# A change to a kernel

A Trainium2 kernel in raw Bass. Each change is traced through the code before it is run; then its result is given, and at the end why.

## The reference

~~~python
import numpy as np
import jax
import jax.numpy as jnp
def _softmax(x, axis=-1):
    return jax.nn.softmax(x, axis=axis)
def _gelu(x):
    return jax.nn.gelu(x, approximate=True)
def _silu(x):
    return jax.nn.silu(x)
def _sigmoid(x):
    return jax.nn.sigmoid(x)
def _layernorm(x, axis=-1, eps=1e-05):
    m = jnp.mean(x, axis=axis, keepdims=True)
    v = jnp.var(x, axis=axis, keepdims=True)
    return (x - m) / jnp.sqrt(v + eps)
def _scatter_add(tgt, idx, src, axis=0):
    return tgt.at[idx].add(src)
def _segment_sum(src, seg, n):
    return jax.ops.segment_sum(src, seg, n)
kernel_name = 'mk_rec_standalone_d1_rec_r8_17ae1a'
def setup_inputs(seed: int=0):
    np.random.seed(seed)
    _w = jnp.asarray
    def _rec_inputs():
        import jax
        import jax.numpy as jnp
        _rk = jax.random.key(seed)
        r_x = -0.000104943 + 0.999951 * jax.random.normal(jax.random.fold_in(_rk, 1), (1024, 24, 1024), jnp.float32)
        return r_x
    r_x = _rec_inputs()
    def _L0_rec_setup():
        import jax, jax.numpy as jnp
        import numpy as np
        B = 1024
        T = 24
        S = 1024
        key = jax.random.key(seed)
        k1, k2, k3, k4, k5 = jax.random.split(key, 5)
        x = jax.random.normal(k1, (B, T, S), dtype=jnp.float32)
        W1 = jax.random.normal(k2, (S, T), dtype=jnp.float32) * (1.0 / np.sqrt(T))
        b1 = jax.random.normal(k3, (S,), dtype=jnp.float32) * 0.01
        W2 = jax.random.normal(k4, (S, S), dtype=jnp.float32) * (1.0 / np.sqrt(S))
        b2 = jax.random.normal(k5, (S,), dtype=jnp.float32) * 0.01
        return {'x': x, 'W1': W1, 'b1': b1, 'W2': W2, 'b2': b2}
    _L0_rec_all = _L0_rec_setup()
    _L0_rec_in = {k: v for k, v in _L0_rec_all.items() if k in ('W1', 'b1', 'W2', 'b2')}
    del _L0_rec_all
    return {'r_x': r_x, 'L0_rec_W1': _L0_rec_in['W1'], 'L0_rec_b1': _L0_rec_in['b1'], 'L0_rec_W2': _L0_rec_in['W2'], 'L0_rec_b2': _L0_rec_in['b2']}
def reference(r_x, L0_rec_W1, L0_rec_b1, L0_rec_W2, L0_rec_b2):
    import jax
    import jax.numpy as jnp
    def _L0_rec_ref(x, W1, b1, W2, b2):
        import jax, jax.numpy as jnp
        import numpy as np
        B = 1024
        T = 24
        S = 1024
        h = jax.nn.sigmoid(jnp.einsum('bts,st->bs', x, W1) + b1)
        return h @ W2.T + b2
    y = _L0_rec_ref(r_x, L0_rec_W1, L0_rec_b1, L0_rec_W2, L0_rec_b2)
    return y
_drawn_inputs = setup_inputs
def setup_inputs(seed=0):
    import zlib
    import numpy as np
    out = dict(_drawn_inputs(seed))
    spreads = {}
    factors = {'L0_rec_b1': 8.0, 'L0_rec_b2': 3.149}
    for name, (base, spread) in spreads.items():
        noise = np.random.default_rng([zlib.crc32(name.encode()), seed]).standard_normal(out[name].shape)
        drawn = base * np.exp(spread * noise) if base else spread * noise
        out[name] = jnp.asarray(drawn.astype(out[name].dtype))
    for name, factor in factors.items():
        out[name] = (out[name] * factor).astype(out[name].dtype)
    return out
~~~

## The kernel

This version passes the check below. Lines that stand in the diff are not repeated here, as marked.

~~~python
from contextlib import ExitStack
import concourse.bass as bass
from concourse import mybir
F32 = mybir.dt.float32
F32R = mybir.dt.float32r
ALU = mybir.AluOpType
# ... lines 7 to 405 stand in the diff
    import concourse.bacc as bacc
    from concourse.bass_utils import run_bass_kernel_spmd as run
    nc = bacc.Bacc("TRN2", target_bir_lowering=False, num_devices=1)
    arrays, args = {}, []
    for name in _INS:
        a = np.ascontiguousarray(inputs[name])
        arrays[f"in_{name}"] = a
        args.append(nc.dram_tensor(f"in_{name}", a.shape, mybir.dt.from_np(a.dtype), kind="ExternalInput").ap())
    rows, cols = inputs["r_x"].shape[0], inputs["L0_rec_W2"].shape[0]
    args.append(nc.dram_tensor("out_y", (rows, cols), F32, kind="ExternalOutput").ap())
    rec_kernel(nc, *args)
    r = run(nc, [arrays], core_ids=[0])
    return r.results[0]["out_y"]
~~~

## The check

Each version is built for the chip and then run in the instruction-level simulator with its race detector on. The run must end, and the outputs must be finite and agree with the reference within bounds. A version can fail by a data race, a semaphore race, a deadlock, NaN or inf, wrong values, a read of memory that it has not written, or a refusal by the build. The simulator fills memory that was never written with NaN and refuses most reads of bytes that still belong to an earlier tile. The race detector takes semaphore waits and drains, with what follows from them, as order. Queue order serves between TensorE's matmuls and transposes, except in the row-tile case below; on another engine it does not order a compute instruction's write after an earlier compute instruction's read, whatever the distance. It also counts as data races, when nothing orders them, two engines on one PSUM bank and 32-partition quadrant, reads included; two matmuls from different row tiles of one tiling mode into one bank and quadrant; and two Pool instructions in which different Q7 cores both read or both write the same 16 partitions, the cores being counted from each operand's start partition. A wait on an engine's compute instruction covers its earlier compute instructions. Most reads of SBUF or PSUM bytes last written under another tensor's name are refused, padding included.

## Change 1, to the kernel above

~~~diff
--- before.py
+++ after.py
@@ -7,399 +7,413 @@
 ACT = mybir.ActivationFunctionType
 P = 128
 BANK = 512
+STAGES = (
+    (0, 0, 4, (3, 10, 14, 18)),
+    (0, 4, 4, (1, 6, 11, 16)),
+    (1, 0, 3, (1, 6, 11, 16)),
+    (1, 3, 3, (1, 6, 11, 16)),
+    (1, 6, 2, (1, 6, 11, 16)),
+)
+NK = 4
 def rec_kernel(nc, x, W1, b1, W2, b2, out):
     B, T, S = x.shape
     O = W2.shape[0]
     JT = BANK // P
-    GROUPS = B // BANK
-    CW = 2
     SC = S // P
-    QB = SC // CW
-    BLOCKS = GROUPS * QB
-    LAST = BLOCKS - 1
-    APART = QB + 1
-    SLOTS = 8
-    RING = 4
-    TURNS = SLOTS // RING
-    TS = T // SLOTS
-    UPS = TS * CW
-    UNITS = SLOTS * UPS
-    XBANKS = 6
     OH = O // BANK
     OUTS = JT * OH
-    EARLY = 5
-    OPEN = 8 - XBANKS
-    STAGES = 4
-    YS = JT
-    W2_AT, W2_EVERY = 2 * UPS, 2
-    H_AT, H_EVERY = XBANKS + 4, 5
-    CHUNK_AT = 40
-    assert B % BANK == 0 and T % SLOTS == 0 and S % (CW * P) == 0 and O == OH * BANK and OH == 2
-    assert UNITS % XBANKS == 0 and SLOTS % RING == 0 and GROUPS == 2 and APART <= LAST and CW == 2
-    assert W2_AT + W2_EVERY * OH * SC <= UNITS - 2 and H_AT + H_EVERY * (OUTS - 1) < UNITS - CW
+    NS = len(STAGES)
+    LAST = NS - 1
+    CMAX = 4
+    RING = 6
+    NATS = 2
+    XBANKS = 6
+    assert (B, T, S, O) == (2 * BANK, 24, 1024, 1024) and OUTS == 8
+    chunks = [s[2] for s in STAGES]
+    units, plain = [], []
+    for g, c0, n, pooled in STAGES:
+        ts = [t for t in range(T) if t not in pooled]
+        order = [("x", t, c) for t in ts[:-2] for c in range(n)]
+        order += [("n", 0, c) for c in range(n)]
+        order += [("x", t, c) for t in ts[-2:] for c in range(n)]
+        units.append(order)
+        plain.append(ts)
+    first_unit = [sum(len(o) for o in units[:i]) for i in range(NS)]
+    UNITS = sum(len(o) for o in units)
+    first_h = [sum(chunks[:i]) for i in range(NS)]
+    item_of, item_end = {}, []
+    for i in range(NS):
+        for t in plain[i]:
+            item_of[i, t] = len(item_end)
+            item_end.append(first_unit[i] + units[i].index(("x", t, chunks[i] - 1)))
+    def chunk_end(i, c):
+        return first_unit[i] + max(v for v, (_, _, cc) in enumerate(units[i]) if cc == c) + 1
     x_v = x.rearrange("(g j p) t s -> g p j t s", p=P, j=JT)
     out_v = out.rearrange("(g j p) o -> g p j o", p=P, j=JT)
     w2_v = W2.rearrange("(h j p) s -> h p j s", p=P, j=JT)
-    b2_v = b2.rearrange("(a o) -> a o", a=1)
     with ExitStack() as ctx:
         def sb(name, shape, dt=F32):
             return ctx.enter_context(nc.sbuf_tensor(name, shape, dt))
         def sem(name):
             return ctx.enter_context(nc.semaphore(name))
-        ring = sb("ring", [P, RING, JT, TS * CW * P])
+        ring = sb("ring", [P, RING, JT, BANK])
+        nat = sb("nat", [P, NATS, JT, BANK])
+        nsum = sb("nsum", [P, JT, BANK])
         w_hi = sb("w_hi", [P, SC, O], F32R)
         w_lo = sb("w_lo", [P, SC, O], F32R)
-        y = sb("y", [P, GROUPS * JT, O])
-        b2row = sb("b2row", [1, O])
+        y = sb("y", [P, JT, O])
+        acc = sb("acc", [P, CMAX, BANK])
+        h = sb("h", [P, CMAX, BANK])
+        h_hi = sb("h_hi", [P, CMAX, BANK], F32R)
+        h_lo = sb("h_lo", [P, CMAX, BANK], F32R)
+        w1all = sb("w1all", [P, NK, S])
         b2all = sb("b2all", [P, O])
-        ones = sb("ones", [1, P])
-        acc = sb("acc", [P, CW, BANK])
-        acc_odd = sb("acc_odd", [P, BANK])
-        h = sb("h", [P, CW, BANK])
-        h_hi = sb("h_hi", [P, CW, BANK], F32R)
-        h_lo = sb("h_lo", [P, CW, BANK], F32R)
-        stage = sb("stage", [P, STAGES, BANK])
         w1 = sb("w1", [P, SC * T])
         b1row = sb("b1row", [SC, P])
         b1col = sb("b1col", [P, SC])
         ident = sb("ident", [P, P])
-        bank = [ctx.enter_context(nc.psum_tensor(f"bank{n}", [P, BANK], F32)) for n in range(8)]
-        x_loaded = [[sem(f"x_loaded{r}_{q}") for q in range(TS)] for r in range(RING)]
-        w2_loaded = [sem(f"w2_loaded{n}") for n in range(OH)]
+        xbank = [ctx.enter_context(nc.psum_tensor(f"xbank{n}", [P, BANK], F32)) for n in range(XBANKS)]
+        pbank = [ctx.enter_context(nc.psum_tensor(f"pbank{n}", [P, BANK], F32)) for n in range(2)]
+        x_loaded = [sem(f"x_loaded{n}") for n in range(RING)]
+        nat_loaded = [sem(f"nat_loaded{n}") for n in range(NATS)]
+        w2_loaded = [sem(f"w2_loaded{n}") for n in range(3)]
         w1_loaded = sem("w1_loaded")
         b1_loaded = sem("b1_loaded")
         b2_loaded = sem("b2_loaded")
         ident_zeroed = sem("ident_zeroed")
         ident_ready = sem("ident_ready")
-        ones_ready = sem("ones_ready")
-        b1_turned = sem("b1_turned")
-        b1_ready = sem("b1_ready")
-        b2_spread = sem("b2_spread")
-        b2_ready = sem("b2_ready")
+        set_turned = sem("set_turned")
+        set_kept = sem("set_kept")
         w2_turned = sem("w2_turned")
         w_hi_ready = sem("w_hi_ready")
         w_lo_ready = sem("w_lo_ready")
         unit_turned = sem("unit_turned")
         unit_added = sem("unit_added")
-        merged = sem("merged")
+        nat_weighed = sem("nat_weighed")
+        nat_freed = sem("nat_freed")
+        nsum_ready = sem("nsum_ready")
         h_ready = sem("h_ready")
         h_hi_ready = sem("h_hi_ready")
         h_lo_ready = sem("h_lo_ready")
         tail_hi = sem("tail_hi")
         tail_lo = sem("tail_lo")
         out_summed = sem("out_summed")
-        out_staged = sem("out_staged")
-        y_written = sem("y_written")
-        y_started = sem("y_started")
+        part_kept = sem("part_kept")
+        b2_added = sem("b2_added")
+        y_added = sem("y_added")
         y_final = sem("y_final")
         group_stored = sem("group_stored")
         stored = sem("stored")
         block = ctx.enter_context(nc.Block())
-        def unit_of(apart, r, k):
-            if apart:
-                c, rc = divmod(r, SLOTS // CW)
-                return rc * UPS + k, c, k * P
-            t, c = divmod(k, CW)
-            return r * TS + t, c, (t * CW + c) * P
-        def chunk_seq(g):
-            return APART * OUTS + (g - APART * CW) * OUTS
         def out_half(n):
-            j, oh = divmod(n % OUTS, OH)
+            j, oh = divmod(n, OH)
             return j, slice(oh * BANK, (oh + 1) * BANK)
-        STAGED = chunk_seq(BLOCKS * CW - 1) - OPEN
-        def tail_bank(n):
-            return bank[XBANKS + n] if n < OPEN else bank[n - OPEN]
+        def w2_raw(n):
+            if n == 0:
+                return [y[:, j, :] for j in range(JT)]
+            both = (h[:, :, :], nat[:, 1, :, :])
+            return [both[j // 2][:, 2 * (j % 2):2 * (j % 2) + 2, :].rearrange("p a b -> p (a b)") for j in range(JT)]
+        def product_steps(i):
+            return OUTS * 3 * chunks[i - 1]
+        def steps_due(i, v):
+            lead, rest = 10, 3
+            span = len(units[i]) - lead - rest
+            return max(0, min(product_steps(i), -(-(v - lead + 1) * product_steps(i) // span)))
+        def outs_due(i, v):
+            return steps_due(i, v) // (3 * chunks[i - 1])
+        W2_FROM, W2_EVERY = 16, 3
+        SETS = {4 + q: q for q in range(1 + NK)}
+        SETS.update({65 + 2 * q: 1 + NK + q for q in range(NK)})
         @block.sync
         def _(sp):
-            def load(i, r, apart=False):
-                w = P if apart else CW * P
-                for k in range(TS * CW * P // w):
-                    t, c, col = unit_of(apart, r, k * (w // P))
-                    src = x_v[i // QB, :, :, t, bass.ds(((i % QB) * CW + c) * P, w)]
-                    sp.dma_start(ring[:, r % RING, :, col:col + w], src).then_inc(x_loaded[r % RING][col // (CW * P)], 16)
-            for r in range(SLOTS):
-                if r >= RING:
-                    sp.wait_ge(unit_turned, (r - RING + 1) * UPS)
-                load(0, r)
-                if r in (1, 3):
-                    n = r // 2
-                    sp.dma_start(y[:, n * JT:(n + 1) * JT, :], w2_v[n]).then_inc(w2_loaded[n], 16)
-            with sp.Fori(1, APART) as i:
-                for r in range(SLOTS):
-                    sp.wait_ge(unit_turned, (i * SLOTS + r - RING + 1) * UPS)
-                    load(i, r)
-            for i in range(APART, BLOCKS):
-                for r in range(SLOTS):
-                    sp.wait_ge(unit_turned, (i * SLOTS + r - RING + 1) * UPS)
-                    load(i, r, apart=True)
+            done = [0] * NS
+            m = 0
+            for i, (g, c0, n, pooled) in enumerate(STAGES):
+                cols = slice(c0 * P, (c0 + n) * P)
+                for t in range(T):
+                    if t in pooled:
+                        if m == 1:
+                            sp.wait_ge(w2_turned, SC)
+                        if m >= NATS:
+                            sp.wait_ge(nat_freed, m - NATS + 1)
+                        sp.dma_start(nat[:, m % NATS, :, :n * P], x_v[g, :, :, t, cols]).then_inc(nat_loaded[m % NATS], 16)
+                        m += 1
+                    else:
+                        q = item_of[i, t]
+                        if q >= RING:
+                            sp.wait_ge(unit_turned, item_end[q - RING] + 1)
+                        sp.dma_start(ring[:, q % RING, :, :n * P], x_v[g, :, :, t, cols]).then_inc(x_loaded[q % RING], 16)
+                    if i == 0 and t == 1:
+                        sp.dma_start(h[:, :, :].rearrange("p (j a) b -> p j (a b)", j=2), w2_v[1][:, 0:2, :]).then_inc(w2_loaded[1], 16)
+                        sp.dma_start(nat[:, 1, :, :].rearrange("p (j a) b -> p j (a b)", j=2), w2_v[1][:, 2:4, :]).then_inc(w2_loaded[2], 16)
+                    if i == 0 and t == 4:
+                        sp.dma_start(y[:, :, :], w2_v[0]).then_inc(w2_loaded[0], 16)
             for n in range(OUTS):
                 j, cols = out_half(n)
                 sp.wait_ge(y_final, n + 1)
-                sp.dma_start(out_v[GROUPS - 1][:, j, cols],
-                             y[:, (GROUPS - 1) * JT + j, cols]).then_inc(stored, 16)
+                sp.dma_start(out_v[1][:, j, cols], y[:, j, cols]).then_inc(stored, 16)
             sp.wait_ge(stored, 16 * OUTS)
             sp.wait_ge(group_stored, 16 * JT)
         @block.tensor
         def _(pe):
-            def turn_slot(i, r, first=False, apart=False, between={}):
-                loads = i * TURNS + r // RING + 1
-                if apart:
-                    loads += (CW - 1) * ((i - APART) * TURNS + r // RING + 1)
-                for k in range(UPS):
-                    u = r * UPS + k
-                    _, _, col = unit_of(apart, r, k)
-                    if k % CW == 0:
-                        pe.wait_ge(x_loaded[r % RING][k // CW], loads * 16)
-                    if not first or u >= XBANKS:
-                        pe.wait_ge(unit_added, i * UNITS + u + 1 - XBANKS)
-                    for j in range(JT):
-                        mm = pe.transpose(bank[u % XBANKS][:, j * P:(j + 1) * P],
-                                          ring[:, r % RING, j, col:col + P], ident[:, :])
-                    mm.then_inc(unit_turned, 1)
-                    if u in between:
-                        between[u](i)
+            def turn_unit(i, v):
+                u = first_unit[i] + v
+                kind, t, c = units[i][v]
+                if u >= XBANKS:
+                    pe.wait_ge(unit_added, u + 1 - XBANKS)
+                if kind == "x":
+                    q = item_of[i, t]
+                    if c == 0:
+                        pe.wait_ge(x_loaded[q % RING], 16 * (q // RING + 1))
+                    tile = ring[:, q % RING, :, c * P:(c + 1) * P]
+                else:
+                    if c == 0:
+                        pe.wait_ge(nsum_ready, i + 1)
+                    tile = nsum[:, :, c * P:(c + 1) * P]
+                for j in range(JT):
+                    mm = pe.transpose(xbank[u % XBANKS][:, j * P:(j + 1) * P], tile[:, j, :], ident[:, :])
+                mm.then_inc(unit_turned, 1)
+            def turn_set(q):
+                if q >= 2:
+                    pe.wait_ge(set_kept, q - 1)
+                if q == 0:
+                    pe.wait_ge(b1_loaded, 16)
+                    pe.transpose(pbank[0][:, 0:SC], b1row[:, :], ident[0:SC, 0:SC]).then_inc(set_turned, 1)
+                    return
+                half, k = divmod(q - 1, NK)
+                if q == 1:
+                    pe.wait_ge(w1_loaded, 16)
+                if q == 1 + NK:
+                    pe.wait_ge(w_lo_ready, OH * SC)
+                for a in range(4):
+                    row = w1[:, bass.ds((half * 4 + a) * T + TS[k], 1)].to_broadcast([P, P])
+                    mm = pe.transpose(pbank[q % 2][:, a * P:(a + 1) * P], row, ident[:, :])
+                mm.then_inc(set_turned, 1)
             def turn_w2(m):
-                n, c = divmod(m, SC)
-                pe.wait_ge(w2_loaded[n], 16)
+                n, c = 1 - m // SC, m % SC
                 if m == 0:
-                    pe.wait_ge(b2_ready, OH)
+                    pe.wait_ge(w2_loaded[1], 16)
+                    pe.wait_ge(w2_loaded[2], 16)
+                    pe.wait_ge(set_kept, 1 + NK)
+                if m == SC:
+                    pe.wait_ge(w2_loaded[0], 16)
                 if m >= 2:
                     pe.wait_ge(w_lo_ready, m - 1)
                 for j in range(JT):
-                    mm = pe.transpose(bank[XBANKS + m % 2][:, j * P:(j + 1) * P],
-                                      y[:, n * JT + j, c * P:(c + 1) * P], ident[:, :])
+                    mm = pe.transpose(pbank[m % 2][:, j * P:(j + 1) * P], w2_raw(n)[j][:, c * P:(c + 1) * P], ident[:, :])
                 mm.then_inc(w2_turned, 1)
-            def multiply(to, n, chunk, chunks, start=True, stop=True):
+            def product_step(b, k):
+                nch = chunks[b]
+                n, r = divmod(k, 3 * nch)
                 j, cols = out_half(n)
-                pairs = [(a, b, c) for c in chunks for a, b in ((h_hi, w_hi), (h_hi, w_lo), (h_lo, w_hi))]
-                for k, (a, b, c) in enumerate(pairs):
-                    mm = pe.matmul(to[:, :], a[:, c, j * P:(j + 1) * P], b[:, chunk + c, cols],
-                                   start=start and k == 0, stop=stop and k == len(pairs) - 1)
-                if stop:
+                if r == 0:
+                    if n == 0:
+                        pe.wait_ge(h_hi_ready, first_h[b] + nch)
+                    if b == 0 and n == 0:
+                        pe.wait_ge(set_kept, 1 + 2 * NK)
+                        pe.wait_ge(w_lo_ready, OH * SC)
+                    if n >= 2 and b % 2 == 0:
+                        pe.wait_ge(part_kept, b // 2 * OUTS + n - 1)
+                    if n >= 2 and b % 2 == 1:
+                        pe.wait_ge(y_added, b // 2 * OUTS + n - 1)
+                    if n < 2 and b > 0 and b % 2 == 0:
+                        pe.wait_ge(y_added, (b // 2 - 1) * OUTS + OUTS - 1 + n)
+                    if n < 2 and b % 2 == 1:
+                        pe.wait_ge(part_kept, b // 2 * OUTS + OUTS - 1 + n)
+                if n == 0 and r == 2 * nch:
+                    pe.wait_ge(h_lo_ready, first_h[b] + nch)
+                if r < 2 * nch:
+                    c, a, w = r // 2, h_hi, (w_hi, w_lo)[r % 2]
+                else:
+                    c, a, w = r - 2 * nch, h_lo, w_hi
+                mm = pe.matmul(pbank[n % 2][:, :], a[:, c, j * P:(j + 1) * P], w[:, STAGES[b][1] + c, cols],
+                               start=r == 0, stop=r == 3 * nch - 1)
+                if r == 3 * nch - 1:
                     mm.then_inc(out_summed, 1)
-            def product(i, n):
-                if n == 0:
-                    pe.wait_ge(h_lo_ready, i * CW)
-                if n >= 2:
-                    pe.wait_ge(out_staged, (i - 1) * OUTS + n - 1)
-                multiply(bank[XBANKS + n % 2], n, ((i - 1) % QB) * CW, range(CW))
-            def chunk_product(g, n, start=0):
-                seq = chunk_seq(g) + n - start
-                if n == start:
-                    pe.wait_ge(h_lo_ready, g + 1)
-                pe.wait_ge(out_staged, seq - 1)
-                c = g % CW
-                multiply(bank[XBANKS + n % 2], n, g % SC - c, range(c, c + 1))
+            TS = STAGES[1][3]
             pe.wait_ge(ident_ready, 1)
-            def spread_biases(i):
-                pe.wait_ge(b1_loaded, 16)
-                pe.transpose(bank[XBANKS + 1][:, 0:SC], b1row[:, :], ident[0:SC, 0:SC]).then_inc(b1_turned, 1)
-                pe.wait_ge(b2_loaded, 16)
-                pe.wait_ge(ones_ready, 1)
-                for n in range(OH):
-                    if n == 1:
-                        pe.wait_ge(b1_ready, 1)
-                    pe.matmul(bank[XBANKS + n][:, :], ones[:, :], b2row[:, n * BANK:(n + 1) * BANK],
-                              start=True, stop=True).then_inc(b2_spread, 1)
-            spread = {W2_AT + W2_EVERY * m: lambda i, m=m: turn_w2(m) for m in range(OH * SC)}
-            spread[UPS - 1] = spread_biases
-            for r in range(SLOTS):
-                turn_slot(0, r, first=True, between=spread)
-            pe.wait_ge(w_lo_ready, OH * SC)
-            spread = {H_AT + H_EVERY * n: lambda i, n=n: product(i, n) for n in range(OUTS)}
-            with pe.Fori(1, APART) as i:
-                for r in range(SLOTS):
-                    turn_slot(i, r, between=spread)
-            spread = {H_AT + 3 * n: lambda i, n=n: product(i, n) for n in range(OUTS)}
-            for g in range(APART * CW, BLOCKS * CW - 2):
-                at = (g - APART * CW) * (UNITS // CW) + CHUNK_AT
+            for i in range(NS):
+                for v in range(len(units[i])):
+                    turn_unit(i, v)
+                    if i == 0:
+                        if v in SETS:
+                            turn_set(SETS[v])
+                        if v >= W2_FROM and (v - W2_FROM) % W2_EVERY == 0 and (v - W2_FROM) // W2_EVERY < OH * SC:
+                            turn_w2((v - W2_FROM) // W2_EVERY)
+                    else:
+                        for k in range(steps_due(i, v - 1) if v else 0, steps_due(i, v)):
+                            product_step(i - 1, k)
+            def tail_bank(n):
+                return pbank[n] if n < 2 else xbank[(UNITS + n - 2) % XBANKS]
+            c_first = STAGES[LAST][1]
+            for c in range(chunks[LAST]):
                 for n in range(OUTS):
-                    spread[at + 5 * n // 2] = lambda i, g=g, n=n: chunk_product(g, n)
-            for n in range(OPEN, OUTS):
-                spread[(BLOCKS - APART) * UNITS - 1 - 3 * (OUTS - 1 - n) // 2] = \
-                    lambda i, n=n: chunk_product(BLOCKS * CW - 2, n, OPEN)
-            for i in range(APART, BLOCKS):
-                here = {u - (i - APART) * UNITS: work for u, work in spread.items()}
-                for r in range(SLOTS):
-                    turn_slot(i, r, apart=True, between=here)
-            for n in range(OPEN):
-                pe.wait_ge(out_staged, STAGED - OPEN + n + 1)
-                multiply(bank[XBANKS + n], n, SC - CW, range(1), stop=False)
-            for n in range(OUTS):
-                pe.wait_ge(tail_lo, n // OH + 1)
-                if n >= OPEN:
-                    pe.wait_ge(unit_added, BLOCKS * UNITS - XBANKS + n - OPEN + 1)
-                multiply(tail_bank(n), n, SC - CW, range(CW - 1, CW), start=n >= OPEN)
+                    j, cols = out_half(n)
+                    if c == 0:
+                        pe.wait_ge(tail_lo, j + 1)
+                        if n < 2:
+                            pe.wait_ge(y_added, LAST // 2 * OUTS - 1 + n)
+                        else:
+                            pe.wait_ge(unit_added, UNITS - XBANKS + n - 2 + 1)
+                    elif n == 0:
+                        pe.wait_ge(tail_lo, JT + c)
+                    for k, (a, w) in enumerate(((h_hi, w_hi), (h_hi, w_lo), (h_lo, w_hi))):
+                        mm = pe.matmul(tail_bank(n)[:, :], a[:, c, j * P:(j + 1) * P], w[:, c_first + c, cols],
+                                       start=c == 0 and k == 0, stop=c == chunks[LAST] - 1 and k == 2)
+                    if c == chunks[LAST] - 1:
+                        mm.then_inc(out_summed, 1)
         @block.vector
         def _(dve):
-            def add_slot(i, r, first=False, apart=False, between={}):
-                for k in range(UPS):
-                    u = r * UPS + k
-                    t, c, _ = unit_of(apart, r, k)
-                    wcol = w1[:, bass.ds(((i % QB) * CW + c) * T + t, 1)]
-                    dve.wait_ge(unit_turned, i * UNITS + u + 1)
-                    to = acc_odd[:, :] if apart and t % 2 else acc[:, c, :]
-                    if t == 0 or apart and t == 1:
-                        if t == 1 and i * CW + c > APART * CW:
-                            dve.wait_ge(merged, (i - APART) * CW + c)
-                        if t == 0 and not first:
-                            dve.wait_ge(h_ready, (i - 1) * CW + c + 1)
-                        nc.vector.tensor_scalar(to, bank[u % XBANKS][:, :], wcol, None,
-                                                ALU.mult).then_inc(unit_added, 1)
-                    else:
-                        dve.wait_ge(unit_added, i * UNITS + u - 1)
-                        nc.vector.scalar_tensor_tensor(out=to, in0=bank[u % XBANKS][:, :], scalar=wcol,
-                                                       in1=to, op0=ALU.mult,
-                                                       op1=ALU.add).then_inc(unit_added, 1)
-                    if u in between:
-                        between[u]()
+            def add_unit(i, v):
+                u = first_unit[i] + v
+                kind, t, c = units[i][v]
+                n = chunks[i]
+                dve.wait_ge(unit_turned, u + 1)
+                if v < n:
+                    if i > 0 and c < chunks[i - 1]:
+                        dve.wait_ge(h_ready, first_h[i - 1] + c + 1)
+                    nc.vector.tensor_scalar(acc[:, c, :], xbank[u % XBANKS][:, :], w1[:, bass.ds((STAGES[i][1] + c) * T + t, 1)],
+                                            None, ALU.mult).then_inc(unit_added, 1)
+                    return
+                dve.wait_ge(unit_added, u - n + 1)
+                if kind == "n":
+                    nc.vector.tensor_tensor(acc[:, c, :], xbank[u % XBANKS][:, :], acc[:, c, :], ALU.add).then_inc(unit_added, 1)
+                else:
+                    nc.vector.scalar_tensor_tensor(out=acc[:, c, :], in0=xbank[u % XBANKS][:, :],
+                                                   scalar=w1[:, bass.ds((STAGES[i][1] + c) * T + t, 1)],
+                                                   in1=acc[:, c, :], op0=ALU.mult, op1=ALU.add).then_inc(unit_added, 1)
             def split_w2(m):
-                n, c = divmod(m, SC)
+                n, c = 1 - m // SC, m % SC
                 cols = slice(n * BANK, (n + 1) * BANK)
                 dve.wait_ge(w_hi_ready, m + 1)
-                nc.vector.tensor_tensor(w_lo[:, c, cols], bank[XBANKS + m % 2][:, :], w_hi[:, c, cols].bitcast(F32),
+                nc.vector.tensor_tensor(w_lo[:, c, cols], pbank[m % 2][:, :], w_hi[:, c, cols].bitcast(F32),
                                         ALU.subtract).then_inc(w_lo_ready, 1)
+            def add_out(b, n):
+                j, cols = out_half(n)
+                dve.wait_ge(out_summed, b * OUTS + n + 1)
+                dve.wait_ge(b2_added, b // 2 * JT + j + 1)
+                nc.vector.tensor_tensor(y[:, j, cols], pbank[n % 2][:, :], y[:, j, cols], ALU.add).then_inc(y_added, 1)
             dve.wait_ge(w1_loaded, 16)
-            spread = {W2_AT + W2_EVERY * m + 2: lambda m=m: split_w2(m) for m in range(OH * SC)}
-            for r in range(SLOTS):
-                add_slot(0, r, first=True, between=spread)
-            with dve.Fori(1, APART) as i:
-                for r in range(SLOTS):
-                    add_slot(i, r)
-            def merge(c, rows=slice(0, BANK)):
-                nc.vector.tensor_tensor(acc[:, c, rows], acc[:, c, rows], acc_odd[:, rows],
-                                        ALU.add).then_inc(merged, 1)
-            def merge_chunk(g):
-                dve.wait_ge(unit_added, APART * UNITS + (g + 1 - APART * CW) * (UNITS // CW))
-                merge(g % CW)
-            for i in range(APART, BLOCKS):
-                spread = {UNITS // CW: lambda i=i: merge_chunk(i * CW)}
-                if i > APART:
-                    spread[0] = lambda i=i: merge_chunk(i * CW - 1)
-                for r in range(SLOTS):
-                    add_slot(i, r, apart=True, between=spread)
-            dve.wait_ge(unit_added, BLOCKS * UNITS)
-            for j in range(JT):
-                merge(CW - 1, slice(j * P, (j + 1) * P))
-            c = CW - 1
-            for j in range(JT):
-                rows = slice(j * P, (j + 1) * P)
-                dve.wait_ge(h_ready, LAST * CW + 1 + j + 1)
-                nc.vector.tensor_copy(h_hi[:, c, rows], h[:, c, rows]).then_inc(tail_hi, 1)
-                dve.wait_ge(tail_hi, j + 1)
-                nc.vector.tensor_tensor(h_lo[:, c, rows], h[:, c, rows], h_hi[:, c, rows].bitcast(F32),
-                                        ALU.subtract).then_inc(tail_lo, 1)
+            for i in range(NS):
+                for v in range(len(units[i])):
+                    add_unit(i, v)
+                    if i == 0 and v >= W2_FROM + 2 and (v - W2_FROM - 2) % W2_EVERY == 0 and (v - W2_FROM - 2) // W2_EVERY < OH * SC:
+                        split_w2((v - W2_FROM - 2) // W2_EVERY)
+                    if i > 0 and (i - 1) % 2 == 1 and v >= 2:
+                        for n in range(outs_due(i, v - 2), outs_due(i, v - 1)):
+                            add_out(i - 1, n)
+            for c in range(chunks[LAST]):
+                pieces = [slice(j * P, (j + 1) * P) for j in range(JT)] if c == 0 else [slice(0, BANK)]
+                for k, rows in enumerate(pieces):
+                    at = c and JT + c - 1 or k
+                    dve.wait_ge(h_ready, first_h[LAST] + at + 1)
+                    nc.vector.tensor_copy(h_hi[:, c, rows], h[:, c, rows]).then_inc(tail_hi, 1)
+                    dve.wait_ge(tail_hi, at + 1)
+                    nc.vector.tensor_tensor(h_lo[:, c, rows], h[:, c, rows], h_hi[:, c, rows].bitcast(F32),
+                                            ALU.subtract).then_inc(tail_lo, 1)
             for n in range(OUTS):
                 j, cols = out_half(n)
-                piece = y[:, (GROUPS - 1) * JT + j, cols]
-                dve.wait_ge(out_summed, STAGED + n + 1)
-                dve.wait_ge(y_written, YS + STAGED - OUTS + OPEN + max(0, n - OPEN + 1))
-                nc.vector.tensor_tensor(piece, tail_bank(n)[:, :], piece, ALU.add).then_inc(y_final, 1)
+                bank = pbank[n] if n < 2 else xbank[(UNITS + n - 2) % XBANKS]
+                dve.wait_ge(out_summed, LAST * OUTS + n + 1)
+                dve.wait_ge(y_added, LAST // 2 * OUTS)
+                nc.vector.tensor_tensor(y[:, j, cols], bank[:, :], y[:, j, cols], ALU.add).then_inc(y_final, 1)
         @block.scalar
         def _(act):
             act.dma_start(w1[:, :].rearrange("p (c t) -> p c t", t=T),
                           W1.rearrange("(c p) t -> p c t", p=P)).then_inc(w1_loaded, 16)
             act.dma_start(b1row[:, :], b1.rearrange("(c p) -> c p", p=P)).then_inc(b1_loaded, 16)
-            act.dma_start(b2row[:, :], b2_v).then_inc(b2_loaded, 16)
-            act.wait_ge(b1_turned, 1)
-            nc.scalar.copy(b1col[:, :], bank[XBANKS + 1][:, 0:SC]).then_inc(b1_ready, 1)
-            for n in range(OH):
-                act.wait_ge(b2_spread, n + 1)
-                nc.scalar.copy(b2all[:, n * BANK:(n + 1) * BANK], bank[XBANKS + n][:, :]).then_inc(b2_ready, 1)
-            act.wait_ge(b2_ready, OH)
+            def keep_set(q):
+                act.wait_ge(set_turned, q + 1)
+                if q == 0:
+                    nc.scalar.copy(b1col[:, :], pbank[0][:, 0:SC]).then_inc(set_kept, 1)
+                    return
+                half, k = divmod(q - 1, NK)
+                nc.scalar.copy(w1all[:, k, half * BANK:(half + 1) * BANK], pbank[q % 2][:, :]).then_inc(set_kept, 1)
+            for q in range(1 + NK):
+                keep_set(q)
+            act.dma_start(b2all[:, :], b2.partition_broadcast(P)).then_inc(b2_loaded, 16)
             for m in range(OH * SC):
-                n, c = divmod(m, SC)
+                n, c = 1 - m // SC, m % SC
                 act.wait_ge(w2_turned, m + 1)
-                nc.scalar.copy(w_hi[:, c, n * BANK:(n + 1) * BANK], bank[XBANKS + m % 2][:, :]).then_inc(w_hi_ready, 1)
-                if SC <= m < SC + JT:
-                    nc.scalar.copy(y[:, m - SC, :], b2all[:, :]).then_inc(y_written, 1)
-            act.wait_ge(b1_ready, 1)
-            def sigmoid(i, c, done, count, rows=slice(0, BANK)):
-                act.wait_ge(done, count)
+                nc.scalar.copy(w_hi[:, c, n * BANK:(n + 1) * BANK], pbank[m % 2][:, :]).then_inc(w_hi_ready, 1)
+            for q in range(1 + NK, 1 + 2 * NK):
+                keep_set(q)
+            def sigmoid(i, c, rows=slice(0, BANK)):
                 nc.scalar.activation(h[:, c, rows], acc[:, c, rows], ACT.Sigmoid,
-                                     bias=b1col[:, bass.ds((i % QB) * CW + c, 1)]).then_inc(h_ready, 1)
-            def high_part(i, c):
-                act.wait_ge(h_ready, i * CW + c + 1)
-                nc.scalar.copy(h_hi[:, c, :], h[:, c, :]).then_inc(h_hi_ready, 1)
-            def copy_piece(seq, n):
-                act.wait_ge(out_summed, seq + 1)
-                act.wait_ge(y_written, YS + seq - STAGES + 1)
-                nc.scalar.copy(stage[:, n % STAGES, :], bank[XBANKS + n % 2][:, :]).then_inc(out_staged, 1)
-            for c in range(CW):
-                sigmoid(0, c, unit_added, UNITS - CW + c + 1)
-            for c in range(CW):
-                high_part(0, c)
-            def copy_and_next_h(i):
-                for n in range(OUTS):
-                    copy_piece((i - 1) * OUTS + n, n)
-                for c in range(CW):
-                    sigmoid(i, c, unit_added, i * UNITS + UNITS - CW + c + 1)
-                for c in range(CW):
-                    high_part(i, c)
-            with act.Fori(1, QB + 1) as i:
-                copy_and_next_h(i)
-            act.wait_ge(y_written, YS + QB * OUTS)
-            def copy_chunk(g, pieces):
-                for n in pieces:
-                    copy_piece(chunk_seq(g) + n, n)
-            def next_h(g):
-                sigmoid(g // CW, g % CW, merged, g + 1 - APART * CW)
-                high_part(g // CW, g % CW)
-            for n in range(OUTS):
-                copy_piece((APART - 1) * OUTS + n, n)
-                if n % OH == 0:
-                    act.dma_start(out_v[0][:, n // OH, :], y[:, n // OH, :]).then_inc(group_stored, 16)
-            next_h(APART * CW)
-            for g in range(APART * CW, BLOCKS * CW - 2):
-                copy_chunk(g, range(EARLY))
-                next_h(g + 1)
-                copy_chunk(g, range(EARLY, OUTS))
-            copy_chunk(BLOCKS * CW - 2, range(OUTS - OPEN))
-            for j in range(JT):
-                sigmoid(LAST, CW - 1, merged, (BLOCKS - APART) * CW - 1 + j + 1, slice(j * P, (j + 1) * P))
+                                     bias=b1col[:, bass.ds(STAGES[i][1] + c, 1)]).then_inc(h_ready, 1)
+            act.wait_ge(set_kept, 1)
+            for i in range(NS):
+                if i > 0 and (i - 1) % 2 == 0:
+                    for n in range(OUTS):
+                        j, cols = out_half(n)
+                        if i == 3 and n == 0:
+                            act.wait_ge(group_stored, 16 * JT)
+                        act.wait_ge(out_summed, (i - 1) * OUTS + n + 1)
+                        nc.scalar.copy(y[:, j, cols], pbank[n % 2][:, :]).then_inc(part_kept, 1)
+                if i == 2:
+                    for j in range(JT):
+                        act.wait_ge(y_added, OH * (j + 1))
+                        act.dma_start(out_v[0][:, j, :], y[:, j, :]).then_inc(group_stored, 16)
+                if i > 0:
+                    act.wait_ge(h_lo_ready, first_h[i])
+                for c in range(chunks[i]):
+                    act.wait_ge(unit_added, chunk_end(i, c))
+                    if i == LAST and c == 0:
+                        for j in range(JT):
+                            sigmoid(i, c, slice(j * P, (j + 1) * P))
+                    else:
+                        sigmoid(i, c)
+                if i < LAST:
+                    act.wait_ge(out_summed, OUTS * i)
+                    for c in range(chunks[i]):
+                        act.wait_ge(h_ready, first_h[i] + c + 1)
+                        nc.scalar.copy(h_hi[:, c, :], h[:, c, :]).then_inc(h_hi_ready, 1)
         @block.gpsimd
         def _(pool):
             nc.gpsimd.memset(ident[:, :], 0.0).then_inc(ident_zeroed, 1)
             pool.wait_ge(ident_zeroed, 1)
             nc.gpsimd.affine_select(out=ident[:, :], in_=ident[:, :], compare_op=ALU.not_equal, fill=1.0, base=0,
                                     pattern=[[-1, P]], channel_multiplier=1).then_inc(ident_ready, 1)
-            nc.gpsimd.memset(ones[:, :], 1.0).then_inc(ones_ready, 1)
-            def low_part(i, c):
-                pool.wait_ge(h_hi_ready, i * CW + c + 1)
-                nc.gpsimd.tensor_tensor(h_lo[:, c, :], h[:, c, :], h_hi[:, c, :].bitcast(F32),
-                                        ALU.subtract).then_inc(h_lo_ready, 1)
-            def add_pieces(g, seq, pieces=range(OUTS), at=0, between={}):
-                pool.wait_ge(y_written, YS + seq)
-                for k, n in enumerate(pieces):
-                    j, cols = out_half(n)
-                    piece = y[:, g * JT + j, cols]
-                    pool.wait_ge(out_staged, seq + k + 1)
-                    nc.gpsimd.tensor_tensor(piece, stage[:, (at + k) % STAGES, :], piece,
-                                            ALU.add).then_inc(y_written, 1)
-                    if n in between:
-                        between[n]()
-            def start_tile(k):
-                nc.gpsimd.tensor_copy(y[:, JT + k, :], b2all[:, :]).then_inc(y_started, 1)
-            for c in range(CW):
-                low_part(0, c)
-            pool.wait_ge(b2_ready, OH)
-            pool.wait_ge(w2_turned, OH * SC)
-            add_pieces(0, 0, between={n: lambda n=n: start_tile(n) for n in range(JT)})
-            with pool.Fori(1, QB) as i:
-                for c in range(CW):
-                    low_part(i, c)
-                add_pieces(0, i * OUTS)
-            pool.wait_ge(y_started, JT)
-            with pool.Fori(QB, APART) as i:
-                for c in range(CW):
-                    low_part(i, c)
-                add_pieces(1, i * OUTS)
-            low_part(APART, 0)
-            for g in range(APART * CW, BLOCKS * CW - 2):
-                add_pieces(1, chunk_seq(g), range(EARLY))
-                low_part((g + 1) // CW, (g + 1) % CW)
-                add_pieces(1, chunk_seq(g) + EARLY, range(EARLY, OUTS), at=EARLY % STAGES)
-            add_pieces(1, chunk_seq(BLOCKS * CW - 2), range(OPEN, OUTS))
+            def weighted_sum(i):
+                g, c0, n, pooled = STAGES[i]
+                ssum = nsum[:, :, :n * P]
+                for k in range(NK):
+                    m = i * NK + k
+                    row = w1all[:, k, c0 * P:(c0 + n) * P].unsqueeze(1).to_broadcast([P, JT, n * P])
+                    slot = nat[:, m % NATS, :, :n * P]
+                    pool.wait_ge(nat_loaded[m % NATS], 16 * (m // NATS + 1))
+                    if k == 0:
+                        if i == 0:
+                            pool.wait_ge(set_kept, 1 + NK)
+                        else:
+                            pool.wait_ge(unit_turned, first_unit[i] - 2 * chunks[i - 1])
+                        if i == 1:
+                            pool.wait_ge(set_kept, 1 + 2 * NK)
+                        nc.gpsimd.tensor_tensor(ssum, slot, row, ALU.mult).then_inc(nat_freed, 1)
+                    else:
+                        nc.gpsimd.tensor_tensor(slot, slot, row, ALU.mult).then_inc(nat_weighed, 1)
+                        pool.wait_ge(nat_weighed, i * (NK - 1) + k)
+                        if k == 1:
+                            pool.wait_ge(nat_freed, m)
+                        add = nc.gpsimd.tensor_tensor(ssum, ssum, slot, ALU.add).then_inc(nat_freed, 1)
+                        pool.wait_ge(nat_freed, m + 1)
+                nc.gpsimd.nop().then_inc(nsum_ready, 1)
+            def low_parts(i):
+                for c in range(chunks[i]):
+                    pool.wait_ge(h_hi_ready, first_h[i] + c + 1)
+                    nc.gpsimd.tensor_tensor(h_lo[:, c, :], h[:, c, :], h_hi[:, c, :].bitcast(F32),
+                                            ALU.subtract).then_inc(h_lo_ready, 1)
+            def add_b2(g):
+                pool.wait_ge(b2_loaded, 16)
+                pool.wait_ge(part_kept, (g + 1) * OUTS)
+                for j in range(JT):
+                    nc.gpsimd.tensor_tensor(y[:, j, :], y[:, j, :], b2all[:, :], ALU.add).then_inc(b2_added, 1)
+            for i in range(NS):
+                weighted_sum(i)
+                if i < LAST:
+                    low_parts(i)
+                if i in (1, 3):
+                    add_b2(i // 2)
 _INS = ["r_x", "L0_rec_W1", "L0_rec_b1", "L0_rec_W2", "L0_rec_b2"]
 def kernel(**inputs):
     import numpy as np
~~~

### Trace

1. The diff, in order.
- Constants: block/group loops go; `STAGES` (five entries of group, first chunk, chunk count, pooled t), `NK`, `NATS = 2`, `RING = 6` and the `units`, `item_of` and `item_end` tables come in.
- Buffers: `ring` is reshaped; `nat`, `nsum`, `w1all` are new; `y` is halved; `acc`, `h`, `h_hi`, `h_lo` get four chunks; `stage`, `ones`, `b2row`, `acc_odd` go. PSUM becomes `xbank0..5` and `pbank0..1`.
- Semaphores: `nat_loaded`, `nat_freed`, `nat_weighed`, `nsum_ready`, `set_turned`, `set_kept`, `part_kept`, `b2_added`, `y_added` are new.
- sync: plain t go to `ring`, pooled t to `nat`; W2 lands in `h`, `nat[:,1]` and `y`.
- tensor: `turn_unit`, `turn_set`, `turn_w2`, `product_step`, tail.
- vector: `add_unit`, `split_w2`, `add_out`, tail.
- scalar: `keep_set`, W2 high parts, sigmoid, `y` partials, stores.
- gpsimd: `weighted_sum`, `low_parts`, `add_b2`.

2. Space per partition, since four buffers grow. ring 6·4·512·4 = 49152; nat 16384; nsum 8192; w_hi and w_lo 65536; y 16384; acc, h, h_hi, h_lo 32768; w1all 16384; b2all 4096; w1 768; b1row 512; b1col 32; ident 512. The total is 210720. The Trainium skill (SBUF) gives about 208 KiB usable after the descriptor scratch. That leaves about 2100 bytes, so it fits. PSUM uses 8 banks of 8.

3. Stage 0 tables. Pooled is (3, 10, 14, 18), n = 4. `ts` = 0, 1, 2, 4, 5, 6, 7, 8, 9, 11, 12, and so on. Items: q0=t0, q1=t1, q2=t2, q3=t4, q4=t5, q5=t6, q6=t7, q7=t8, q8=t9, q9=t11. Units v = 4q..4q+3 belong to item q while t is outside the last two, so v=36..39 are t=11.

4. Start of the sync queue. t0 and t1 go to slots 0 and 1, then W2 half 1 goes to `h` and `nat[:, 1]`; t2 to slot 2; t3 is pooled, m=0, `nat` slot 0, no wait; t4 to slot 3, then W2 half 0 to `y`; t5 and t6 to slots 4 and 5. t7 is q6 and waits `unit_turned` ≥ `item_end[0] + 1` = 4. t8 waits 8, t9 waits 12. Each reused slot's last transpose is covered by its wait.

5. Early tensor and scalar work. Sets 0..4 are turned after v = 4..8. Set q≥2 runs `pe.wait_ge(set_kept, q - 1)`, which covers the copy of set q-2, the previous user of `pbank[q % 2]`. `keep_set` follows in the same order. `turn_w2(0)` waits `set_kept` ≥ 5, which frees both pbanks; m≥2 waits `w_lo_ready` ≥ m-1, and `split_w2` waits `w_hi_ready`, so the scalar read, the vector read and the next write of a pbank are ordered. The W2 view of `h` as two rows of 1024 matches `w2_raw(1)`, j=0,1 in `h` and j=2,3 in `nat[:, 1]`. No race here.

6. Early vector work. Unit u waits `unit_turned` ≥ u+1; a later add waits `unit_added` ≥ u-3, which is the add at u-4 on the same `acc[:, c]`. `xbank[u % 6]` is rewritten only after `unit_added` ≥ u-5. These counts close.

7. The new sharing of `nat` slot 1 between W2 and pooled x. Sync at t=10 has m=1:
`if m == 1: sp.wait_ge(w2_turned, SC)`, with SC = 1024/128 = 8. This is needed because m=1 overwrites W2 rows that `turn_w2(0..7)` reads. Can the tensor queue reach eight increments before anything later on sync is needed?
`turn_w2(m)` is issued after unit v = 16 + 3m: m=0 at 16, m=1 at 19, m=2 at 22, m=3 at 25, m=4 at 28, m=5 at 31, m=6 at 34, m=7 at 37. After v=35, `w2_turned` is 7 at most.
Next on the tensor queue is `turn_unit(0, 36)`: kind x, c=0, q = `item_of[0, 11]` = 9. It executes `pe.wait_ge(x_loaded[q % RING], 16 * (q // RING + 1))`, that is `x_loaded[3]` ≥ 32. The first 16 came from t4 (q3). The second 16 comes only from t=11's load.

8. Can t=11's load have been issued already? The sync loop runs t in ascending order, and t=10's wait stands before t=11. That wait wants 8; the eighth increment comes from `turn_w2(7)`, after units 36 and 37. Unit 36 wants t=11. Sync waits for tensor and tensor waits for sync.

9. Does another queue break it? `w2_turned` is incremented only in `turn_w2`, and `x_loaded[3]` only by sync ring loads with q % 6 = 3. The t=11 load's own wait, `item_end[3] + 1` = 16, is satisfied but never reached. An off-by-one check: there are nine plain t below 10 (ten values less t=3), giving units 0..35, and the eighth W2 turn sits at 37. It misses by two units. The cycle holds on every schedule.

10. State of the rest at the stop. Vector finishes the adds through u=35, including `split_w2(6)` after v=36? That split stands at v = 18 + 18 = 36, and unit 36 is never turned, so vector stops at `unit_turned` ≥ 37. This does not matter to turns 0..6, since `turn_w2(6)` needs only `w_lo_ready` ≥ 5, which is the split of m=4 at v=30. Scalar waits for `w2_turned` 8. Pool has multiplied `nat` slot 0 for m=0 and waits for `nat_loaded[1]`. Nothing there raises an unordered access.

11. Pool's weights, in brief. `turn_set` takes column `TS[k]` with `TS = STAGES[1][3]` = (1, 6, 11, 16) for both halves. Stage 0 pools t = 3, 10, 14, 18 but multiplies by `w1all[:, k, 0:512]`, which holds W1 at t = 1, 6, 11, 16. No set holds stage 0's weights. Four of 24 terms of group 0, chunks 0..3 would be wrong, giving finite wrong values. This would show only in a run that reached its end.

12. The `nop` on gpsimd with `nsum_ready`: the PSUM page of the Trainium skill warns that an increment on a nop is no completion signal. Here `pool.wait_ge(nat_freed, m + 1)` precedes it, and that count comes from the last add itself, so the sum has landed.

13. Ranking. The cycle between `sp.wait_ge(w2_turned, SC)` at t=10 and `x_loaded[3]` ≥ 32 at unit 36 is certain and lies in stage 0, before any output. The mismatched pooled weights are a second fault that the first hides. The accesses traced before the stop are ordered. The forecast is a deadlock.

Verdict before the run: it deadlocks (chance of passing: 2 in 100).

### Result

The version deadlocked.

~~~text
DeadlockException: Deadlock detected!
simulate(): machine quiescent with 53 timeline(s) still parked — deadlock:
  core 0 I-2774: parked on SemWait { wait: SyncWait { sync_type: semaphore, id: 121, ant_name: Some("unit_turned"), wait_mode: sem_ge_imm, wait_value: Some(37), wait_reg: None }, receive_overhead_ns: 11 }
  core 0 I-3815: parked on SemWait { wait: SyncWait { sync_type: semaphore, id: 118, ant_name: Some("w2_turned"), wait_mode: sem_ge_imm, wait_value: Some(8), wait_reg: None }, receive_overhead_ns: 8 }
  core 0 I-3964: parked on SemWait { wait: SyncWait { sync_type: semaphore, id: 107, ant_name: Some("nat_loaded1"), wait_mode: sem_ge_imm, wait_value: Some(16), wait_reg: None }, receive_overhead_ns: 35 }
[cut]
~~~

## Trying a fix

Steps 7 to 9 found it: I-3815's `w2_turned` 8 is sync's wait at pooled t=10, I-2774's `unit_turned` 37 is vector's wait for unit 36. Unit 37 must precede that wait. Step 11's weights in `w1all` also need one pooled tuple for all stages.

~~~diff
--- before.py
+++ after.py
@@ -9,9 +9,9 @@
 BANK = 512
 STAGES = (
-    (0, 0, 4, (3, 10, 14, 18)),
-    (0, 4, 4, (1, 6, 11, 16)),
-    (1, 0, 3, (1, 6, 11, 16)),
-    (1, 3, 3, (1, 6, 11, 16)),
-    (1, 6, 2, (1, 6, 11, 16)),
+    (0, 0, 4, (3, 11, 14, 18)),
+    (0, 4, 4, (3, 11, 14, 18)),
+    (1, 0, 3, (3, 11, 14, 18)),
+    (1, 3, 3, (3, 11, 14, 18)),
+    (1, 6, 2, (3, 11, 14, 18)),
 )
 NK = 4
~~~

With t=11 pooled, t=10 becomes item 9 and is loaded before the wait, so units 36 to 39 and `turn_w2(7)` can run. `TS` now matches every stage. Unit counts and space stay the same. Later stages take pooled tiles at other points; their `nat_freed` waits depend only on earlier units and `low_parts`. A fault in the stages that the stopped run never reached is the remaining risk. Chance of passing: 80 in 100.

The patched version passed the check.

The run confirms that the two tuple changes together end the deadlock and pass the value check; neither was run alone, and the patched version was not run on a chip. It cures both faults and keeps the W2 borrow, giving up only the separate places per stage. By count, `W2_FROM = 14` would also break the cycle, but not mend the weights. "depend only on earlier units and `low_parts`" is false: they also rest on `nat_loaded` and `set_kept`. "I-3815's `w2_turned` 8 is sync's wait" does not follow from the message: scalar waits for the same count before its copy m=7, as step 10 says. The number 3815 lies between vector's 2774 and Pool's 3964, and the code writes scalar's queue between those two, so the line is most likely scalar's. Sync's wait would then stand in the cut lines. "Unit 37 must precede that wait" is too strict: as long as `turn_w2(7)` comes after unit 37, only the x loads that units 36 and 37 need must stand before the wait in sync's queue.

## Why change 1 failed

The deciding rule is that each queue runs its waits in order, so a wait must be met by work that needs nothing queued behind it. It comes from the code, and the printed waits agree with it: `w2_turned` stayed below 8 and unit 36 was never turned. The tensor queue's wait on `x_loaded[3]` is not among the printed lines. The earlier kernel loaded W2 into `y` only, so no x load waited directly on W2 turns. A chip would hang too: unsatisfiable semaphore waits are the first cause the Trainium skill (debugging hangs) lists.

The trace in hindsight. Steps 7 to 9 decided it and hold. Step 11's second fault is real by the code, but no run showed it alone, since the deadlock came first. The pass of the patched version also shows that the later stages, which the stopped run never reached, end with correct values and without a reported race.

To carry over. When a load borrows a buffer and waits for its old contents to be consumed, count the last item the load queue issues before that wait and check that the consumer's final release comes before its first need of a later item.
